# State-space block, Toeplitz mixing and gated LoRA feed-forward with layer norms

A Trainium2 kernel in Tile, and a series of changes to it. Each change is traced through the code, then its result is given.

A first scope runs the input normalisation, projections and state-space part and leaves its result in the DRAM tiles `first`. A second scope walks `HX` = 32 heads: each pass of `for h in range(HX)` builds Toeplitz convolutions on TensorE into the PSUM tiles `y0` and `y1`, contracts them with `cT` on VectorE, and carries on the gates, LoRA products and feed-forward of the heads before it. Heads 1 to 30 are taken two at a time by `Pair`, which forms a 2 by 2 block product from seven half products with operand sums `S[1]` to `S[4]` made on GpSimd. The last head is finished after the loop. Tile derives the semaphores from the accesses and from the `tc.add_manual_dep` calls in `wait_for`, and the pools' `bufs` counts, often 1, decide when a tile of a tag can be written again.

## The inputs

The reference program's inputs, by name, type and shape:

~~~text
x: float32 [16, 256, 512]
fside_S2_0: float32 [256]
ctx_2048: float32 [16, 256, 512]
L0_attn_w_norm: float32 [512]
L0_attn_W_in: float32 [2576, 512]
L0_attn_w_conv: float32 [1024, 1, 4]
L0_attn_dt_bias: float32 [16]
L0_attn_A_log: float32 [16]
L0_attn_W_h2i: float32 [1024, 16]
L0_attn_W_out: float32 [512, 1024]
L0_xattn_k: float32 [32, 512]
L0_ffn_W: float32 [512, 512]
L0_ffn_b: float32 [512]
L0_ffn_lora_A: float32 [8, 16, 512]
L0_ffn_lora_B: float32 [8, 512, 16]
L0_ffn_gate_w: float32 [8, 512]
L0_ffn_gate_b: float32 [8]
~~~

## The kernel

This version passes the check below. Parts that the changes do not touch are left out, as marked.

~~~python
from contextlib import ExitStack
import concourse.bass as bass
import concourse.tile as tile
from concourse import mybir
from concourse.masks import make_identity
from concourse._compat import with_exitstack
F32 = mybir.dt.float32
AF = mybir.ActivationFunctionType
ALU = mybir.AluOpType
AX = mybir.AxisListType
PSUM = bass.MemoryType.PSUM
P = 128
B, S, D = 16, 256, 512
KD = D // P
NTOK = B * S
DI = 1024
NI = DI // P
H1, NST = 16, 16
HT = H1 * NST // P
HH = P // NST
RMS_EPS = 1.1920929e-07
LN_EPS = 1e-05
GT = 512
TT = GT // P
GB = GT // S
NH = 8
HX = S // NH
NL = D // P
NE, R = 8, 16
HP = P // 2
BLOCKS_IN, SWAPPED_IN = (0, 1, 3, 2), (2, 3)
BLOCKS_OUT, SWAPPED_OUT = (1, 0, 2, 3), (1, 2)
GIVEN = ((2, 1), (3, 0), (2, 0), (3, 1), (3, 2))
FULL_AT = {(2, 1): 0, (1, 0): 0, (3, 0): 1, (2, 0): 2, (3, 1): 3, (3, 2): 4}
SHARED_AT, DIAGONAL_AT = 3, 5
NT, NC = 6, 6
FIRST = ((1, 0), (2, 0), (2, 1), (3, 0), (3, 1), (3, 2))
AHEAD = ((2, 0), (2, 1), (3, 0), (3, 1), (3, 2), (1, 0))
QUADRANTS = (
# ... lines 40 to 43 left out
ER = NE * R
NG = NE + ER
WARM = 8
def layer_norm_stats(nc, pool, nhalf, src, tag):
    st = pool.tile([P, 6], F32, tag=f"st_{tag}", name=f"st_{tag}")
    nc.vector.bn_stats(st, src)
    mv = pool.tile([P, 2], F32, tag=f"mv_{tag}", name=f"mv_{tag}")
    nc.vector.bn_aggr(mv, st)
    ve = pool.tile([P, 1], F32, tag=f"ve_{tag}", name=f"ve_{tag}")
    nc.vector.tensor_scalar_add(ve, mv[:, 1:2], LN_EPS)
    rs = pool.tile([P, 1], F32, tag=f"rs_{tag}", name=f"rs_{tag}")
    nc.gpsimd.tensor_tensor(rs, ve, nhalf[:, 0:1], ALU.pow)
    return mv, rs
# ... lines 57 to 81 left out
):
    nc = tc.nc
    const = ctx.enter_context(tc.tile_pool(name="const", bufs=1))
    ident = const.tile([P, P], F32, name="ident")
    make_identity(nc, ident)
    nhalf = const.tile([P, TT], F32, name="nhalf")
    nc.gpsimd.memset(nhalf, -0.5)
    ctx.enter_context(tc.manual_schedule())
    dram = ctx.enter_context(tc.tile_pool(name="dram", bufs=1, space=bass.MemoryType.DRAM))
    SH = S // P
    first = [dram.tile([B, P, D], F32, name=f"first{i}") for i in range(SH)]
    wp = ctx.enter_context(tc.tile_pool(name="w", bufs=1))
    big = ctx.enter_context(tc.tile_pool(name="big", bufs=2))
    q2 = ctx.enter_context(tc.tile_pool(name="q2", bufs=2))
    q3 = ctx.enter_context(tc.tile_pool(name="q3", bufs=3))
    ps_t = ctx.enter_context(tc.tile_pool(name="ps_t", bufs=2, space=PSUM))
    NQ, BQ = 2, B // 2
    def load_T(h):
        both = big.tile([P, NQ * NL * BQ * NH * NH + NT * P], F32, tag="big", name="kv")
        kv, T = both[:, 0 : NQ * NL * BQ * NH * NH], both[:, NQ * NL * BQ * NH * NH :]
        T = T.rearrange("p (k l) -> p k l", l=P)
        nc.sync.dma_start(T, toep[h])
        return kv.rearrange("p (q k b j i) -> p q (k b) j i", q=NQ, k=NL, j=NH, i=NH), T
    def load_c(h):
        cT = q3.tile([P, NQ, NC, BQ * NH], F32, tag="cT", name="cT")
        nc.sync.dma_start(cT, ctxT[h])
        return cT
    def load_v(h):
        vn = q3.tile([P, D], F32, tag="vn", name="vn", bufs=1)
        sh, hs = divmod(h, P // NH)
        nc.sync.dma_start(vn, first[sh][:, hs * NH : (hs + 1) * NH, :])
        return vn
    def turned_v(vn, pool, tag):
        tr = pool.tile([P, NQ, NL, BQ * NH], F32, tag=tag, name="tr")
        for k, blk in enumerate(BLOCKS_IN):
            nc.tensor.transpose(tr[:, :, k, :], vn[:, blk * P : (blk + 1) * P], ident)
        vT = q2.tile([P, NQ, NL, BQ * NH], F32, tag="vT", name="vT")
        kept = nc.scalar.copy(vT, tr)
        return vT, tr, kept
    def products(vT, cT, kv, q, ks=(0, NL // 2), kept=None):
        full = [P, NL * BQ // 2, NH, NH]
        for k in ks:
# ... lines 124 to 135 left out
    def wait_for(ins, other):
        tc.add_manual_dep(
# ... lines 138 to 144 left out
    with ExitStack() as s1:
        w1 = s1.enter_context(tc.tile_pool(name="w1", bufs=1))
        xp = s1.enter_context(tc.tile_pool(name="x1", bufs=2 * TT))
        p1 = s1.enter_context(tc.tile_pool(name="p1", bufs=1))
        p2 = s1.enter_context(tc.tile_pool(name="p2", bufs=2))
        gp = s1.enter_context(tc.tile_pool(name="gp", bufs=NI // 2))
        ps_s = s1.enter_context(tc.tile_pool(name="ps_s", bufs=2, space=PSUM))
        ps_mm = s1.enter_context(tc.tile_pool(name="ps_mm", bufs=4, space=PSUM))
# ... lines 153 to 155 left out
        def load_x(g):
            xs = []
            for t in range(TT):
                xt = xp.tile([P, D], F32, tag="xt", name="xt")
# ... lines 160 to 162 left out
        xnT = p1.tile([P, KD, GT], F32, name="xnT")
# ... lines 164 to 169 left out
        XT = [p1.tile([P, 2, S], F32, name=f"XT{i}") for i in range(4)]
        for i in range(4):
            Xs[f"T{i + 1}"] = XT[i]
        def load_xT(g, queue):
            queue.dma_start(xnT, xTg[:, :, g * GT : (g + 1) * GT])
        A11, A12, A22, S3, S1, S2, S4 = range(7)
        def first_token_sum(eng):
            eng.tensor_tensor(Xs["T1"], Xs["12"], Xs["11"], ALU.subtract)
        def other_token_sums(eng):
            eng.tensor_tensor(Xs["T2"], Xs["22"], Xs["T1"], ALU.subtract)
            eng.tensor_tensor(Xs["T3"], Xs["22"], Xs["12"], ALU.subtract)
            eng.tensor_tensor(Xs["T4"], Xs["21"], Xs["T2"], ALU.subtract)
# ... lines 182 to 188 left out
        wn = wp.tile([P, KD], F32, name="wn")
        nc.sync.dma_start(wn, w_norm)
        w_xi = big.tile([P, NI // 2, 7, 2, P], F32, tag="big", name="w_xi")
        w_z = big.tile([P, NI // 2, 7, 2, P], F32, tag="big", name="w_z")
# ... lines 193 to 199 left out
        wc = w1.tile([P, NI, 4], F32, name="wc")
        nc.sync.dma_start(wc, w_conv)
        w_dt = w1.tile([P, KD, 2 * H1], F32, name="w_dt")
        nc.sync.dma_start(w_dt, WdtT)
        dtb = w1.tile([P, 1], F32, name="dtb")
        nc.sync.dma_start(dtb, dt_bias.partition_broadcast(P // H1))
        A = w1.tile([P, 1], F32, name="A")
# ... lines 207 to 209 left out
        w_bc = w1.tile([P, 2, 7, 2, P], F32, name="w_bc")
        nc.sync.dma_start(w_bc[:, :, 0:4], Wbc)
        w_h = w1.tile([P, 2, 2, P], F32, name="w_h")
# ... lines 213 to 218 left out
        HC = NI // 2
        w_o = {}
        def load_w_o(r, j):
            t = w1.tile([P, HC, S], F32, tag=f"w_o{r}{j}", name="w_o")
            nc.sync.dma_start(
                t, WoutT.rearrange("(r c p) (j d) -> r j p c d", r=2, p=P, j=2)[r, j]
            )
            w_o[r, j] = [t[:, c, :] for c in range(HC)]
# ... lines 227 to 229 left out
        parts = [q2.tile([P, 2, S], F32, tag="vT", name="w_o_sum") for _ in range(2)]
        parts += [q3.tile([P, 3, S], F32, tag="cT", name="w_o_sum") for _ in range(3)]
# ... lines 232 to 249 left out
        xis = [p1.tile([P, GB, S + 3], F32, name=f"xi{i}") for i in range(4)]
        for t in xis:
            nc.gpsimd.memset(t[:, :, 0:3], 0.0)
        mean = w1.tile([P, 2, NST], F32, name="mean")
# ... lines 254 to 256 left out
        sel = w1.tile([P, HT, 2, 2 * H1], F32, name="sel")
        nc.gpsimd.memset(sel, 0.0)
        def bank():
            return ps_mm.tile([P, 512], F32, tag="mm", name="mm")
# ... lines 261 to 270 left out
        def begin_products(w, p, third):
            al, be = [
                ps_s.tile([P, 512], F32, tag="s", name="s") if third else bank() for _ in range(2)
            ]
            product(al[:, 0:S], w, p, A11, "11", start=True)
            return al, be
# ... lines 277 to 284 left out
        def first_sums(al, be, to):
            u = p2.tile([P, S], F32, tag="u", name="u", bufs=3)
# ... lines 287 to 291 left out
        def last_products(al, be, w, p):
            product(al[:, 0:S], w, p, A12, "21", upon=True)
            product(be[:, 0:S], w, p, S4, "22", upon=True)
            product(be[:, S:], w, p, A22, "T4", upon=True)
        def last_sums(al, be, u, to, func):
            nc.scalar.activation(to[0], al[:, 0:S], func)
            nc.vector.tensor_tensor(to[1], u, be[:, 0:S], ALU.add)
            nc.vector.tensor_tensor(to[2], u, be[:, S:], ALU.add)
        def rms(xs, both=False):
            n = len(xs)
            ss = p2.tile([P, TT], F32, tag="ss", name="ss")[:, 0:n]
            for t in range(n):
                sq = p2.tile([P, D], F32, tag="acc", name="sq", bufs=6)
# ... lines 305 to 310 left out
            ms = p2.tile([P, TT], F32, tag="ms", name="ms")[:, 0:n]
            nc.vector.tensor_scalar(ms, ss, 1.0 / D, RMS_EPS, ALU.mult, ALU.add)
            rstd = p2.tile([P, TT], F32, tag="rstd", name="rstd")[:, 0:n]
# ... lines 314 to 324 left out
        row = dram.tile([TT, P], F32, name="row")
        def to_dram(rstd):
            nc.sync.dma_start(row.rearrange("t p -> p t"), rstd)
            return p2.tile([P, GT], F32, tag="acc", name="rt", bufs=6)
        def load_along_tokens(rt):
            nc.sync.dma_start(
                rt, row.rearrange("t p -> (t p)").partition_broadcast(P)
            )
        def normed(rt, kcs=range(KD)):
            for kc in kcs:
                nc.vector.scalar_tensor_tensor(
                    xnT[:, kc, :], xnT[:, kc, :], wn[:, kc : kc + 1], rt, ALU.mult, ALU.mult
                )
        both = dram.tile([2, H1, GT], F32, name="both")
        def decays():
            d_lg = ps_t.tile([P, 2, P], F32, tag="tr", name="d_lg")
# ... lines 341 to 351 left out
            two = p1.tile([P, 2, P], F32, tag="two", name="two")
            e, u1 = [p1.tile([P, P], F32, tag=n, name=n) for n in ("e", "u1")]
# ... lines 354 to 379 left out
        def spread(x, ht):
            t = p2.tile([P, GT], F32, tag="spread", name="spread", bufs=3)
# ... lines 382 to 394 left out
        def idle(n):
            ps = bank()
            for _ in range(n):
                nc.tensor.matmul(ps[:, 0:P], ident, ident, start=True, stop=True)
        rt = ps_t.tile([P, GT], F32, tag="tr", name="rt")
# ... lines 400 to 423 left out
        def chunk_sum(w, cols):
            if cols == D:
                total = q3.tile([P, D], F32, tag="vn", name="w_sum", bufs=1)
            else:
                total = p1.tile([P, cols], F32, name="g_sum")
# ... lines 429 to 432 left out
        def centred(w, cols, total):
            ps = ps_t.tile([P, 512], F32, tag="tr", name="mw")
# ... lines 435 to 446 left out
        for g in range(groups):
# ... lines 448 to 453 left out
            def places(kind, p):
# ... lines 455 to 457 left out
                if kind == "z":
                    pair = gp.tile([P, 2, GT], F32, tag="zs", name="zs")
# ... lines 460 to 462 left out
                else:
                    two = [p2.tile([P, GT], F32, tag=kind, name=kind) for _ in range(2)]
# ... lines 465 to 467 left out
            def mixed(c):
                xi = xis[c % 4]
                acc = p2.tile([P, GB, S], F32, tag="acc", name="acc", bufs=6)
# ... lines 471 to 481 left out
            def head_means(ht):
                xm = ps_t.tile([P, GT], F32, tag="tr", name="xm")
# ... lines 484 to 492 left out
            def stepped(xm, dtS):
                m = p2.tile([P, GT], F32, tag="acc", name="m", bufs=6)
                nc.vector.tensor_tensor(m, xm, dtS, ALU.mult)
                return m
# ... lines 497 to 503 left out
            def outputs(ht):
                nc.vector.tensor_tensor(Bs[ht], Bs[ht], Cs[ht], ALU.mult)
# ... lines 506 to 512 left out
            def finish_products():
                kind, p, al, be, u, to = before
                last_products(al, be, kinds[kind], p)
# ... lines 516 to 529 left out
            for i, (kind, p) in enumerate(order):
# ... lines 531 to 548 left out
                if i == 9:
                    yps = ps_t.tile([P, S], F32, tag="tr", name="yps")
# ... lines 551 to 578 left out
                if i == 9:
                    yT = q3.tile([P, S], F32, tag="vn", name="yT", bufs=1)
# ... lines 581 to 606 left out
            def spread_heads(cc):
                pss = [
                    bank() if q < 2 else ps_t.tile([P, GT], F32, tag="tr", name="wh")
# ... lines 610 to 622 left out
            def gated(cc, pss):
                for q, ps in enumerate(pss):
                    b, k = divmod(q, 2)
                    z = zpairs[2 * cc + k][:, :, b * S : (b + 1) * S]
                    nc.vector.tensor_tensor(z, z, ps.rearrange("p (e s) -> p e s", e=2), ALU.mult)
# ... lines 628 to 635 left out
            def two_and_two(tiles):
                return [t[:, k, :] for t in tiles for k in range(2)]
            def out_sums(name, tiles, a, b, op):
                own[name] = two_and_two(tiles)
                for c in range(HC):
                    ins = nc.vector.tensor_tensor(own[name][c], own[a][c], own[b][c], op)
                return ins
            def acc_tiles():
                return [
                    p2.tile([P, 2, S], F32, tag="acc", name="z_sum", bufs=6) for _ in range(2)
                ]
# ... lines 647 to 656 left out
            def out_begin(n):
                al, be = [
                    bank() if n else ps_s.tile([P, 512], F32, tag="s", name="s")
# ... lines 660 to 664 left out
            def out_middle(n, al, be):
                out_product(be[:, 0:S], n, "S1", "T1", stop=True)
                out_product(al[:, S:], n, "S2", "T2", stop=True)
            def out_middle_sums(n, al, be):
                u = p2.tile([P, S], F32, tag="u", name="u", bufs=3)
# ... lines 670 to 723 left out
            else:
                finish_sums()
                gated(1, spread_heads(1))
                for n, t in enumerate((0, 2, 1, 3)):
                    ps = ps_s.tile([P, 512], F32, tag="s", name="s") if n in (0, 3) else bank()
# ... lines 729 to 750 left out
            if g == 0:
                skip_bc = wp.tile([P, S], F32, name="skip_bc")
                nc.sync.dma_start(skip_bc, skip.partition_broadcast(P))
                w_gl = wp.tile([P, KD, NG + 1], F32, name="w_gl")
                nc.gpsimd.memset(w_gl[:, :, NG:], 1.0 / D)
                nc.sync.dma_start(w_gl[:, :, 0:NG], WglT.rearrange("(k p) e -> p k e", p=P))
                w_f = wp.tile([P, KD, D], F32, name="w_f")
                nc.sync.dma_start(w_f, WffnT.rearrange("(k p) o -> p k o", p=P))
                b_bc = wp.tile([P, D], F32, name="b_bc")
                nc.sync.dma_start(b_bc, b_ffn.partition_broadcast(P))
                gb_bc = wp.tile([P, NE], F32, name="gb_bc")
                nc.sync.dma_start(gb_bc, gate_b.partition_broadcast(P))
                tri = wp.tile([P, NE, NE], F32, name="tri")
# ... lines 764 to 766 left out
                share = wp.tile([P, P], F32, name="share")
                nc.gpsimd.memset(share, 1.0 / D)
    with ExitStack() as s2:
        w2 = s2.enter_context(tc.tile_pool(name="w2", bufs=1, reuse_waits="tile"))
        p2 = s2.enter_context(tc.tile_pool(name="r2", bufs=2, reuse_waits="tile"))
        ps_b = s2.enter_context(
            tc.tile_pool(name="ps_b", bufs=1, space=PSUM, reuse_waits="tile")
        )
        ps_y = s2.enter_context(
            tc.tile_pool(name="ps_y", bufs=1, space=PSUM, reuse_waits="tile")
        )
        full = [P, NQ * NL * BQ, NH]
        def skip_sums(h, kv):
            sk = p2.tile(full, F32, tag="sk", name="sk")
            own = kv.rearrange("p q k j i -> p (q k) (j i)")[:, :, 0 : NH * NH : NH + 1]
            nc.gpsimd.tensor_tensor(
                sk,
                own,
                skip_bc[:, h * NH : (h + 1) * NH].unsqueeze(1).to_broadcast(full),
                ALU.mult,
            )
            return sk
        def skip_sum(sk):
            ws = p2.tile([P, NQ, NL * BQ], F32, tag="ws", name="ws")
            nc.vector.tensor_reduce(ws.rearrange("p q k -> p (q k)"), sk, AX.X, ALU.add)
            return ws
        def skip_term(cT, ws, behind):
            t = p2.tile([P, NQ, NL * BQ, NH], F32, tag="sk", name="t")
# ... lines 795 to 804 left out
        def with_residual(t, vT):
            o = p2.tile([P, NQ, NL, BQ * NH], F32, tag="o", name="o")
# ... lines 807 to 818 left out
        def new_y():
            return [
                ps_y.tile([P, 2, BQ * NH * NH], F32, tag=f"y{i}", name=f"y{i}") for i in range(2)
            ]
        def bank_of(y, lb):
            n = BLOCKS_OUT.index(lb)
            return y[2] if len(y) > 2 and lb == 2 else y[n // 2][:, n % 2, :]
        def moving(kv, q, mb):
            k = BLOCKS_IN.index(mb)
            return kv[:, q, k * BQ : (k + 1) * BQ].rearrange("p b j i -> p (b j i)")
        def prepared(kv, T):
            xs = p2.tile([P, NQ, BQ * NH * NH], F32, tag="xs", name="xs")
            Td = p2.tile([P, 2, P], F32, tag="Td", name="Td")
            def pair_sum(q):
                return nc.gpsimd.tensor_tensor(
                    xs[:, q], moving(kv, q, 0), moving(kv, q, 1), ALU.add
                )
            def differences():
                nc.gpsimd.tensor_tensor(
                    Td, T[:, 0:2], T[:, 2:4], ALU.subtract
                )
            return xs, Td, pair_sum, differences
        def seeded(y, T, xs, q, apart=False):
            seed = bank_of(y, 3)
            if apart:
                seed = ps_b.tile([P, BQ * NH * NH], F32, tag="al", name="yc")
            nc.tensor.matmul(seed, T[:, SHARED_AT, :], xs[:, q], start=True, stop=True)
            return seed
        def spread_seed(y, seed, apart=False):
            if apart:
                nc.scalar.copy(bank_of(y, 3), seed)
            for a, b in ((0, HP), (HP, 0)):
                nc.scalar.copy(bank_of(y, 2)[b : b + HP], seed[a : a + HP])
        def convolve(y, kv, T, Td, q, late=False, ahead=None, steps=()):
            begun = set() if late else {2, 3}
            def full(lb, mb, w):
                nc.tensor.matmul(
                    bank_of(y, lb),
                    w,
                    moving(kv, q, mb),
                    start=not late and lb not in begun,
                    stop=False,
                    skip_group_check=True,
                )
                begun.add(lb)
            def quadrant(lb, a, b):
                r, c = a ^ (lb in SWAPPED_IN), b ^ (lb in SWAPPED_OUT)
                start = lb not in begun and (lb, c) not in begun
                begun.add((lb, c))
                rows, cols = [slice(i * HP, (i + 1) * HP) for i in (r, c)]
                return nc.tensor.matmul(
                    bank_of(y, lb)[cols],
                    T[rows, DIAGONAL_AT, (b - a) * HP : (b - a + 1) * HP],
                    moving(kv, q, lb)[rows],
                    start=start,
                    stop=False,
                    skip_group_check=True,
                )
            if not late:
                full(1, 0, T[:, FULL_AT[1, 0], :])
                full(3, 2, T[:, FULL_AT[3, 2], :])
                full(3, 0, Td[:, 1, :])
                full(2, 1, Td[:, 0, :])
            begin = [quadrant(*e) for e in QUADRANTS[:4]]
            one = p2.tile([P, 1], F32, tag="one", name="one")
            seen = nc.scalar.copy(one, nhalf[:, 0:1])
            for ins in begin:
                wait_for(seen, ins)
            for e in QUADRANTS[4:8]:
                quadrant(*e)
            for e in QUADRANTS[8:]:
                wait_for(quadrant(*e), seen)
            if late:
                for n, (lb, mb) in enumerate(FIRST if ahead is None else AHEAD):
                    if n == 0 and ahead is not None:
                        ahead()
                    if n < len(steps):
                        steps[n]()
                    full(lb, mb, T[:, FULL_AT[lb, mb], :])
        def multiplied(y, cT, q, i):
            pr = p2.tile([P, P, NH], F32, tag="pr", name="pr")
            nc.vector.tensor_tensor(
                pr.rearrange("p (k b j) i -> p k b j i", k=2, j=NH),
                y[i].rearrange("p k (b j i) -> p k b j i", j=NH, i=NH),
                cT[:, q, 4 * i : 4 * i + 2].rearrange("p k (b i) -> p k b i", i=NH)
                .unsqueeze(3).to_broadcast([P, 2, BQ, NH, NH]),
                ALU.mult,
            )
            return pr
        def reduced(pr, red, q, i):
            nc.vector.tensor_reduce(
                red[:, q, 2 * i : 2 * i + 2, :].rearrange("p k t -> p (k t)"), pr, AX.X, ALU.add
            )
        def contract(y, cT, red, q, order):
            prs = [multiplied(y, cT, q, i) for i in order]
            for i, pr in zip(order, prs):
                reduced(pr, red, q, i)
        def centred_squares(src, total, tag, between=None):
            nm = p2.tile([P, 1], F32, tag=f"nm_{tag}", name=f"nm_{tag}")
# ... lines 918 to 921 left out
            else:
                nc.gpsimd.tensor_scalar(nm, total, -1.0 / D, None, ALU.mult)
            if between is not None:
                between()
            sq = p2.tile([P, D], F32, tag="sq", name="sq")
            var = p2.tile([P, 1], F32, tag=f"var_{tag}", name=f"var_{tag}")
            nc.scalar.activation(sq, src, AF.Square, bias=nm, accum_out=var)
            rs = p2.tile([P, 1], F32, tag=f"rs_{tag}", name=f"rs_{tag}")
            nc.gpsimd.tensor_scalar(var, var, 1.0 / D, LN_EPS, ALU.mult, ALU.add)
            nc.gpsimd.tensor_tensor(rs, var, nhalf[:, 0:1], ALU.pow)
            return nm, rs
        def gates(gl, rs, room):
            seen, rank = [room[:, 2 * NE * NE + n * NE :][:, 0:NE] for n in range(2)]
            lg = p2.tile([P, NE], F32, tag="lg", name="lg")
            for to in (seen, lg):
                nc.vector.scalar_tensor_tensor(to, gl[:, 0:NE], rs, gb_bc, ALU.mult, ALU.add)
            nm = p2.tile([P, 1], F32, tag="nm", name="nm")
            nc.vector.tensor_reduce(nm, lg, AX.X, ALU.max, negate=True)
            ex = p2.tile([P, NE], F32, tag="ex", name="ex")
            nc.scalar.activation(ex, lg, AF.Exp, bias=nm)
            sq = [P, NE, NE]
            own = lg.unsqueeze(2).to_broadcast(sq)
            other = seen.unsqueeze(1).to_broadcast(sq)
            cmp = room[:, 0 : 2 * NE * NE].rearrange("p (a two b) -> p a two b", two=2, b=NE)
            nc.vector.tensor_tensor(cmp[:, :, 1, :], other, own, ALU.is_equal)
            nc.vector.tensor_tensor(cmp[:, :, 0, :], other, own, ALU.is_gt)
            nc.vector.tensor_tensor(cmp[:, :, 1, :], cmp[:, :, 1, :], tri, ALU.mult)
            nc.vector.tensor_reduce(rank, cmp, AX.XY, ALU.add)
            den = p2.tile([P, 1], F32, tag="den", name="den")
            nc.vector.scalar_tensor_tensor(
                ex, rank, 1.5, ex, ALU.is_lt, ALU.mult, accum_out=den
            )
            nc.vector.reciprocal(den, den)
            xa = p2.tile([P, NE, R], F32, tag="xa", name="xa")
            nc.vector.scalar_tensor_tensor(
                xa,
                gl[:, NE:NG].rearrange("p (e r) -> p e r", r=R),
                den,
                ex.unsqueeze(2).to_broadcast([P, NE, R]),
                ALU.mult,
                ALU.mult,
            )
            return xa
        def finish(h, parts, rs, between=None):
            x3 = p2.tile([P, D], F32, tag="x3", name="x3")
            total = p2.tile([P, len(parts)], F32, tag=f"sum_c{len(parts)}", name="sum_c")
            for n, (cols, ps, own) in enumerate(parts):
                nc.vector.scalar_tensor_tensor(
                    x3[:, cols], ps, rs, own, ALU.mult, ALU.add, accum_out=total[:, n : n + 1]
                )
            nm, rs = centred_squares(x3, total, "c", between)
            nb = p2.tile([P, 1], F32, tag="nb", name="nb")
            nc.gpsimd.tensor_tensor(nb, nm, rs, ALU.mult)
            return h, x3, nb, rs
        def store(h, x3, nb, rs):
            res = p2.tile([P, D], F32, tag="res", name="res")
            nc.scalar.activation(res, x3, AF.Identity, bias=nb, scale=rs)
            nc.sync.dma_start(out[h * P : (h + 1) * P, :], res)
        w_lb = w2.tile([ER, D], F32, name="w_lb")
# ... lines 981 to 987 left out
        def ahead():
            vT_ahead.append(turned_v(vns.pop(0), ps_t, "tr"))
            vns.append(load_v(2))
            cTs.append(load_c(2))
        def squares(o_l):
            sq = p2.tile([P, D], F32, tag="sq", name="sq")
            nc.scalar.activation(sq, o_l.rearrange("p k t -> p (k t)"), AF.Square)
            def folded():
                for n in (D // 2, D // 4):
                    nc.gpsimd.tensor_tensor(sq[:, 0:n], sq[:, 0:n], sq[:, n : 2 * n], ALU.add)
            return sq[:, 0:P], folded
        def products_with_gates(o_l, sq):
            gl = ps_t.tile([P, D], F32, tag="tr", name="gl")
            for kc in range(KD):
                nc.tensor.matmul(
                    gl[:, 0 : NG + 1], o_l[:, kc, :], w_gl[:, kc, :],
                    start=(kc == 0), stop=(kc == KD - 1),
                )
            last = nc.tensor.matmul(
                gl[:, NG + 1 : NG + 2], sq, share[:, 0:1],
                start=True, stop=True, skip_group_check=True,
            )
            m2 = p2.tile([P, 1], F32, tag="m2", name="m2")
            wait_for(nc.scalar.activation(m2, gl[:, NG : NG + 1], AF.Square), last)
            return gl, m2
        def spread_of(gl, m2):
            var = p2.tile([P, 1], F32, tag="var_b", name="var_b")
            nc.vector.scalar_tensor_tensor(
                var, gl[:, NG + 1 : NG + 2], LN_EPS, m2, ALU.add, ALU.subtract
            )
            rs = p2.tile([P, 1], F32, tag="rs_h", name="rs_h", bufs=4)
            nc.gpsimd.tensor_tensor(rs, var, nhalf[:, 0:1], ALU.pow)
            return rs
        def turned_gates(xa, room):
            xat = room[0:ER, 0:P]
            nc.tensor.transpose(xat, xa.rearrange("p e r -> p (e r)"), ident)
            xaT = p2.tile([ER, P], F32, tag="xaT", name="xaT")
            nc.scalar.copy(xaT, xat)
            return xaT
        HD = D // 2
        LO, HI, ALL = slice(0, HD), slice(HD, D), slice(0, D)
        XAT = slice(D - P, D)
        def lora(ps, xaT, cols, start=False):
            nc.tensor.matmul(
                ps[:, cols], xaT, w_lb[:, cols], start=start, stop=True, skip_group_check=True
            )
        def feed_forward(base, o_l, kcs, first=False):
            for kc in kcs:
                nc.tensor.matmul(
# ... lines 1037 to 1039 left out
        def corner(k, n):
            return w_f[:, 2 * k : 2 * k + 2, n * HD : (n + 1) * HD]
        Tw = w2.tile([P, 4, 2, HD], F32, name="Tw")
# ... lines 1043 to 1057 left out
        class Pair:
            def __init__(self, f, o_l):
                self.f, self.o = f, [o_l]
                self.rs, self.xaT = [], []
                self.S = {}
            def half(self, head, k):
                return self.o[head][:, 2 * k : 2 * k + 2, :]
            def sums(self, n, one, other, op):
                S = p2.tile([P, 2, P], F32, tag=f"S{n}", name="S", bufs=1)
                nc.gpsimd.tensor_tensor(S, one, other, op)
                self.S[n] = S
            def sums_first(self):
                self.sums(1, self.half(1, 0), self.half(1, 1), ALU.add)
                self.sums(3, self.half(0, 0), self.half(1, 0), ALU.subtract)
            def sums_second(self):
                self.sums(2, self.S[1], self.half(0, 0), ALU.subtract)
            def sums_third(self):
                self.sums(4, self.half(0, 1), self.S[2], ALU.subtract)
            def first(self):
                self.al = ps_b.tile([P, D], F32, tag="al", name="al")
                self.be = ps_b.tile([P, D], F32, tag="be", name="be")
                half_product(self.al[:, LO], self.half(0, 0), corner(0, 0), True)
                self.u = p2.tile([P, HD], F32, tag="u", name="u", bufs=1)
                nc.scalar.copy(self.u, self.al[:, LO])
            def third_and_fifth(self):
                half_product(self.be[:, HI], self.S[3], Tw[:, 2], True)
                half_product(self.be[:, LO], self.S[1], Tw[:, 0])
            def sixth(self):
                half_product(self.al[:, HI], self.S[2], Tw[:, 1])
            def second(self):
                half_product(self.al[:, LO], self.half(0, 1), corner(1, 0))
            def common(self):
                u, m = self.u, p2.tile([P, HD], F32, tag="m", name="m", bufs=1)
                nc.vector.tensor_tensor(u, u, self.al[:, HI], ALU.add)
                nc.vector.tensor_tensor(m, u, self.be[:, HI], ALU.add)
                nc.vector.tensor_tensor(m, m, self.be[:, LO], ALU.add)
                self.m = m
            def scaled(self, what, head, cols, name):
                to = p2.tile([P, HD], F32, tag=name, name=name, bufs=1)
                nc.gpsimd.tensor_scalar(to, what, self.rs[head], None, ALU.mult)
                nc.gpsimd.tensor_tensor(to, to, b_bc[:, cols], ALU.add)
                return to
            def scaled_first(self):
                self.own = {1: self.scaled(self.u, 0, HI, "ua")}
            def scaled_others(self):
                self.own[2] = self.scaled(self.u, 1, LO, "ub")
                self.own[3] = self.scaled(self.m, 1, HI, "mb")
            def fourth(self):
                half_product(self.be[:, LO], self.S[4], corner(1, 1))
            def seventh(self):
                half_product(self.be[:, HI], self.half(1, 1), Tw[:, 3])
            def lora_of_first(self):
                lora(self.al, self.xaT[0], LO)
                nc.tensor.matmul(
                    self.be[:, LO], self.xaT[0], w_lb[:, HI], start=False, stop=True,
                    skip_group_check=True,
                )
            def lora_of_second(self):
                nc.tensor.matmul(
                    self.be[:, HI], self.xaT[1], w_lb[:, LO], start=False, stop=True,
                    skip_group_check=True,
                )
                lora(self.al, self.xaT[1], HI, True)
            def parts(self, head):
                if head == 0:
                    return (LO, self.al[:, LO], b_bc[:, LO]), (HI, self.be[:, LO], self.own[1])
                return (LO, self.be[:, HI], self.own[2]), (HI, self.al[:, HI], self.own[3])
            def finish(self, head, between=None):
                return finish(self.f + head, self.parts(head), self.rs[head], between)
        last, alone, turning = None, None, None
        pair, closing, ready = None, None, None
        for h in range(HX):
            nxt, ff, f = h + 1 < HX, last is not None, h - 1
            second = ff and f > 0 and f % 2 == 0
            (kv, T), cT, vT = kvs.pop(0), cTs.pop(0), vT_next
            xs, Td, _, _ = more_next
            if ff:
                o_f, red_f, y_f, cT_f = last
                order = (1, 0)
                prs = [multiplied(y_f, cT_f, 1, i) for i in order]
            y = new_y()
            if h:
                if nxt:
                    v_after = turned_v(vns.pop(0), ps_t, "tr")
                    kvs.append(load_T(h + 1))
                    if h + 2 < HX:
                        vns.append(load_v(h + 2))
                        cTs.append(load_c(h + 2))
                opened = pair if pair is not None and len(pair.o) == 2 else None
                if alone is not None:
                    feed_forward(alone[0], alone[1], (2, 3))
                if opened is not None:
                    opened.sixth()
                if closing is not None:
                    closing.seventh()
                xaT = turned_gates(*turning) if turning is not None else None
                if pair is not None:
                    pair.xaT.append(xaT)
                seed = seeded(y, T, xs, 0, h == 1)
                spread_seed(y, seed, h == 1)
                if ready is not None:
                    store(*ready)
                    ready = None
                if alone is not None:
                    lora(alone[0], xaT, ALL)
                if opened is not None:
                    opened.second()
                if closing is not None:
                    closing.lora_of_second()
            if h < 2:
                weight_differences((3, 1) if h == 0 else (2, 4))
            if ff:
                for i, pr in zip(order, prs):
                    reduced(pr, red_f, 1, i)
                o_l = p2.tile([P, NL, P], F32, tag="ol", name="ol", bufs=3)
# ... lines 1173 to 1177 left out
                )
                sq, folded = squares(o_l)
                if alone is not None:
                    base, _, rs_f = alone
                    ready = finish(0, ((ALL, base, b_bc),), rs_f, folded)
                    alone = None
                elif closing is not None:
                    ready = closing.finish(1, folded)
                    closing = None
                else:
                    folded()
                if pair is not None and len(pair.o) == 2:
                    pair.common()
                    closing, pair = pair, None
                if second:
                    pair.o.append(o_l)
                    pair.sums_first()
                    if not nxt:
                        pair.sums_second()
                        pair.sums_third()
            red = p2.tile([P, NQ, NL, BQ * NH], F32, tag="red", name="red")
            convolve(y, kv, T, Td, 0, late=h == 0, ahead=None if h else ahead)
            if h == 0:
                v_after = vT_ahead[0]
            ws = skip_sum(sk_next)
            behind = None
            if nxt:
                kv_n, T_n = kvs[0]
                cT_n, (vT_next, v_n, kept) = cTs[0], v_after
# ... lines 1207 to 1210 left out
            else:
                prs = []
                products(v_n, cT_n, kv_n, 0, (0,), kept)
                prs = [multiplied(y, cT, 0, i) for i in (1, 0)]
                behind = products(v_n, cT_n, kv_n, 0, (NL // 2,), kept)
                for i, pr in zip((1, 0), prs):
                    reduced(pr, red, 0, i)
            y = new_y()
            o = with_residual(skip_term(cT, ws, behind), vT)
            if ff:
                gl, m2 = products_with_gates(o_l, sq)
                if second:
                    pair.first()
                if closing is not None:
                    closing.fourth()
                    closing.scaled_first()
                if not nxt:
                    pair.sixth()
                rs = spread_of(gl, m2)
                if second and nxt:
                    pair.sums_second()
                if f == 0:
                    base = ps_b.tile([P, D], F32, tag="al", name="base")
                    feed_forward(base, o_l, (0,), True)
            if nxt:
                seed = seeded(y, T, xs, 1, h == 0)
            if ff:
                if f == 0:
                    feed_forward(base, o_l, (1,))
                    alone = base, o_l, rs
                elif second:
                    pair.third_and_fifth()
                else:
                    pair = Pair(f, o_l)
                if f:
                    pair.rs.append(rs)
                if closing is not None:
                    closing.lora_of_first()
            if ready is not None:
                store(*ready)
                ready = None
            if nxt:
                spread_seed(y, seed, h == 0)
            if nxt:
                products(v_n, cT_n, kv_n, 1)
                more_next = prepared(kv_n, T_n)
                more_next[2](0)
                more_next[3]()
                sk_next = skip_sums(h + 1, kv_n)
                more_next[2](1)
            if ff:
                if second and nxt:
                    pair.sums_third()
                if not nxt:
                    pair.common()
                turning = gates(gl, rs, gl[:, NG + 2 :]), gl[:, XAT]
            if nxt:
                convolve(y, kv, T, Td, 1)
                if closing is not None:
                    ready = closing.finish(0, closing.scaled_others)
            else:
                pair.scaled_first()
                pair.scaled_others()
                y.append(ps_t.tile([P, BQ * NH * NH], F32, tag="tr", name="y2"))
            last = (o, red, y, cT)
        o_f, red_f, y_f, cT_f = last
        o_l = {}
        def contracted(src, ks):
            n = len(ks)
            pr = p2.tile([P, P, NH], F32, tag="pr", name="pr")
            pr = pr[:, 0 : n * BQ * NH]
            cs = 0 if ks[0] < 2 else 2
            cs = slice(ks[0] + cs, ks[0] + cs + n)
            nc.vector.tensor_tensor(
                pr.rearrange("p (k b j) i -> p k b j i", k=n, j=NH),
                src.rearrange("p k (b j i) -> p k b j i", j=NH, i=NH),
                cT_f[:, 1, cs].rearrange("p k (b i) -> p k b i", i=NH)
                .unsqueeze(3).to_broadcast([P, n, BQ, NH, NH]),
                ALU.mult,
            )
            ks = slice(ks[0], ks[0] + n)
            nc.vector.tensor_reduce(
                red_f[:, 1, ks, :].rearrange("p k t -> p (k t)"), pr, AX.X, ALU.add
            )
            summed(1, ks)
        def summed(q, ks):
            for k in range(ks.start, ks.stop):
                if k not in o_l:
                    o_l[k] = p2.tile([P, NQ, BQ * NH], F32, tag=f"ol{k}", name="ol", bufs=1)
            for k in range(ks.start, ks.stop):
                nc.vector.tensor_tensor(
                    o_l[k][:, q, :], o_f[:, q, k, :], red_f[:, q, k, :], ALU.add
                )
        def own(k):
            return o_l[k].rearrange("p q t -> p (q t)")
        def norms_and_gates(*ks):
            for k in ks:
                nc.tensor.transpose(tr[:, k, :], own(k), ident)
            for k in ks:
                nc.tensor.matmul(
                    gl[:, 0:NG], own(k), w_gl[:, k, 0:NG], start=(k == 0), stop=(k == 3),
                    skip_group_check=True,
                )
        def feed(k):
            nc.tensor.matmul(
                base, own(k), w_f[:, k, :], start=(k == 0), stop=False, skip_group_check=True
            )
        def turn():
            pair.xaT.append(turned_gates(*turning))
            pair.fourth()
            summed(0, slice(0, NL))
            contracted(y_f[0], (0, 1))
        ready = []
        def rest():
            ready.append(pair.finish(0))
            pair.seventh()
            pair.lora_of_second()
        convolve(
            y_f, kv, T, Td, 1, True, steps=(pair.second, turn, pair.lora_of_first, rest)
        )
        tr = ps_t.tile([P, KD, P], F32, tag="tr", name="tr")
        base = ps_y.tile([P, 2, D], F32, tag="y0", name="y0")[:, 0, :]
        contracted(y_f[2].unsqueeze(1), (2,))
        gl = ps_t.tile([P, D], F32, tag="tr", name="gl")
        contracted(y_f[1][:, 1:2, :], (3,))
        norms_and_gates(0, 1)
        feed(0)
        norms_and_gates(2, 3)
        for k in (1, 2, 3):
            feed(k)
        _, rs = layer_norm_stats(nc, p2, nhalf, tr.rearrange("p c l -> p (c l)"), "b")
        xaT = turned_gates(gates(gl, rs, gl[:, NG:]), gl[:, XAT])
        nc.tensor.matmul(base, xaT, w_lb, start=False, stop=True, skip_group_check=True)
        store(*ready[0])
        store(*pair.finish(1))
        x3 = p2.tile([P, D], F32, tag="x3", name="x3")
        nc.vector.scalar_tensor_tensor(x3, base, rs, b_bc, ALU.mult, ALU.add)
        mv, rs = layer_norm_stats(nc, p2, nhalf, x3, "c")
        nc.vector.tensor_scalar(x3, x3, mv[:, 0:1], rs, ALU.subtract, ALU.mult)
        nc.sync.dma_start(out[(HX - 1) * P : HX * P, :], x3)
def kernel(**inputs):
# ... lines 1352 to 1356 left out
    def places(blk, swapped):
        return blk * P + (np.arange(P) + (HP if blk in swapped else 0)) % P
# ... lines 1359 to 1368 left out
    toep = kpad[:, np.where(lags < 0, 0, lags + P)]
    order_in = np.concatenate([places(i, SWAPPED_IN) for i in range(NL)])
    rows_out = np.concatenate([places(i, SWAPPED_OUT) for i in BLOCKS_OUT])
    ctx = a["ctx_2048"].reshape(2, B // 2, HX, NH, D)
    blocks = [places(1, SWAPPED_OUT)] + [places(i, SWAPPED_IN) for i in BLOCKS_IN]
    blocks.append(places(3, SWAPPED_OUT))
    ctxT = np.stack([ctx[..., i] for i in blocks]).transpose(3, 5, 1, 0, 2, 4)
    W_in = a["L0_attn_W_in"]
    def pairs(w):
        w = w.reshape(-1, 2, P, 2, 2, P).transpose(5, 0, 1, 3, 4, 2)
        return np.stack([w[:, :, 0, 0], w[:, :, 0, 1], w[:, :, 1, 1], w[:, :, 1, 0]], axis=2)
# ... lines 1380 to 1404 left out
    for name, v in given.items():
        v = np.ascontiguousarray(v)
        arrays[f"in_{name}"] = v
        args.append(
            nc.dram_tensor(f"in_{name}", v.shape, mybir.dt.from_np(v.dtype), kind="ExternalInput").ap()
        )
    args.append(nc.dram_tensor("out_0", (NTOK, D), F32, kind="ExternalOutput").ap())
# ... lines 1412 to 1417 left out
~~~

## The check

Each version is built for the chip and then run in the instruction-level simulator with its race detector on. The run must end, and the outputs must be finite and agree with the reference within bounds. A version can fail by a data race (a PSUM bank conflict among them), a semaphore race, a deadlock, NaN or inf, wrong values, a read of memory that it has not written, or a refusal by the build. The simulator fills memory that was never written with NaN and refuses most reads of bytes that still belong to an earlier tile. Tile gives a tile its slot at its first write; tiles of one tag take their slots in the order in which the code first writes them, while other ready work may be reordered; a deadlock over slots is found when the kernel is built.

## Change 1, to the kernel above

~~~diff
--- before.py
+++ after.py
@@ -1192,9 +1192,6 @@
                 if second:
                     pair.o.append(o_l)
                     pair.sums_first()
-                    if not nxt:
-                        pair.sums_second()
-                        pair.sums_third()
             red = p2.tile([P, NQ, NL, BQ * NH], F32, tag="red", name="red")
             convolve(y, kv, T, Td, 0, late=h == 0, ahead=None if h else ahead)
             if h == 0:
@@ -1224,10 +1221,8 @@
                 if closing is not None:
                     closing.fourth()
                     closing.scaled_first()
-                if not nxt:
-                    pair.sixth()
                 rs = spread_of(gl, m2)
-                if second and nxt:
+                if second:
                     pair.sums_second()
                 if f == 0:
                     base = ps_b.tile([P, D], F32, tag="al", name="base")
@@ -1259,21 +1254,34 @@
                 sk_next = skip_sums(h + 1, kv_n)
                 more_next[2](1)
             if ff:
-                if second and nxt:
+                if second:
                     pair.sums_third()
-                if not nxt:
-                    pair.common()
+                if closing is not None:
+                    closing.scaled_others()
                 turning = gates(gl, rs, gl[:, NG + 2 :]), gl[:, XAT]
             if nxt:
                 convolve(y, kv, T, Td, 1)
                 if closing is not None:
-                    ready = closing.finish(0, closing.scaled_others)
+                    ready = closing.finish(0)
             else:
+                pair.sixth()
+                pair.common()
                 pair.scaled_first()
                 pair.scaled_others()
                 y.append(ps_t.tile([P, BQ * NH * NH], F32, tag="tr", name="y2"))
+                def turn():
+                    pair.xaT.append(turned_gates(*turning))
+                    pair.fourth()
+                def rest():
+                    pair.seventh()
+                    pair.lora_of_second()
+                convolve(
+                    y, kv, T, Td, 1, True,
+                    steps=(pair.second, turn, pair.lora_of_first, rest),
+                )
             last = (o, red, y, cT)
         o_f, red_f, y_f, cT_f = last
+        tr = ps_t.tile([P, KD, P], F32, tag="tr", name="tr")
         o_l = {}
         def contracted(src, ks):
             n = len(ks)
@@ -1315,23 +1323,12 @@
             nc.tensor.matmul(
                 base, own(k), w_f[:, k, :], start=(k == 0), stop=False, skip_group_check=True
             )
-        def turn():
-            pair.xaT.append(turned_gates(*turning))
-            pair.fourth()
-            summed(0, slice(0, NL))
-            contracted(y_f[0], (0, 1))
-        ready = []
-        def rest():
-            ready.append(pair.finish(0))
-            pair.seventh()
-            pair.lora_of_second()
-        convolve(
-            y_f, kv, T, Td, 1, True, steps=(pair.second, turn, pair.lora_of_first, rest)
-        )
-        tr = ps_t.tile([P, KD, P], F32, tag="tr", name="tr")
-        base = ps_y.tile([P, 2, D], F32, tag="y0", name="y0")[:, 0, :]
+        summed(0, slice(0, NL))
+        contracted(y_f[0], (0, 1))
+        base, gl = [new_y()[0][:, n, :] for n in range(2)]
+        ready = [pair.finish(0)]
         contracted(y_f[2].unsqueeze(1), (2,))
-        gl = ps_t.tile([P, D], F32, tag="tr", name="gl")
+        ready.append(pair.finish(1))
         contracted(y_f[1][:, 1:2, :], (3,))
         norms_and_gates(0, 1)
         feed(0)
@@ -1340,9 +1337,9 @@
             feed(k)
         _, rs = layer_norm_stats(nc, p2, nhalf, tr.rearrange("p c l -> p (c l)"), "b")
         xaT = turned_gates(gates(gl, rs, gl[:, NG:]), gl[:, XAT])
+        for one in ready:
+            store(*one)
         nc.tensor.matmul(base, xaT, w_lb, start=False, stop=True, skip_group_check=True)
-        store(*ready[0])
-        store(*pair.finish(1))
         x3 = p2.tile([P, D], F32, tag="x3", name="x3")
         nc.vector.scalar_tensor_tensor(x3, base, rs, b_bc, ALU.mult, ALU.add)
         mv, rs = layer_norm_stats(nc, p2, nhalf, x3, "c")
~~~

The change moves the last late `convolve` into the loop's final pass, forms `S[2]` and `S[4]` later there, runs `closing.scaled_others()` earlier, takes `base` and `gl` from `new_y()`, and finishes both heads before storing. Two things are to be checked: whether `S[2]` and `S[4]` are written before `sixth` and `fourth` read them, and whether `base` and `gl` can both hold PSUM under tag `y0`.

The last pass has `h` = 31, `f` = 30 and `second` true. There `pair.sums_second()` follows `spread_of(gl, m2)`, and `pair.sums_third()` stands under the next `if second:`. `pair.sixth()` comes later, in the `else:` branch, and `pair.fourth()` later still, in `turn`. Each matmul therefore finds its sum already written in code order, and Tile makes it wait for the GpSimd write. This place holds.

`new_y()` stands inside the comprehension, so it runs twice and makes two `y0` tiles: `base` is half 0 of one, `gl` half 1 of the other. `ps_y` has `bufs=1`, one `y0` slot. `contracted(y_f[0], (0, 1))` frees it, and `norms_and_gates(0, 1)` takes it by writing `gl`.

`feed(0)` next writes `base` and finds 0 slots free. `gl` is let go only after `norms_and_gates(2, 3)`, `gates` and `turned_gates`. Under `tc.manual_schedule()` those matmuls stand behind `feed(0)` on TensorE, whose MATMULs start in program order by the Trainium skill's TensorE page. `feed(0)` waits for the release and the release waits behind `feed(0)`: a deadlock.

Verdict: it deadlocks.

Result: the version deadlocked.

~~~text
DeadlockException: Deadlock detected!
Tile y0_10196 (needed by I-10240, InstMatmult from kernel.py::1323) is waiting for a slot of tag 'y0' (without tag= or offset=, a tile's tag is its name) of pool 'ps_y' (bufs=1); all of that tag's slots are held by y0_10198.
If the tiles on a line above must be live at the same time, raise bufs= for their tag or give some of them another tag.
  line 1409, in kernel: with tile.TileContext(nc) as tc:
~~~

## Change 2, to the kernel above

~~~diff
--- before.py
+++ after.py
@@ -1224,10 +1224,8 @@
                 if closing is not None:
                     closing.fourth()
                     closing.scaled_first()
-                if not nxt:
-                    pair.sixth()
                 rs = spread_of(gl, m2)
-                if second and nxt:
+                if second:
                     pair.sums_second()
                 if f == 0:
                     base = ps_b.tile([P, D], F32, tag="al", name="base")
@@ -1259,21 +1257,34 @@
                 sk_next = skip_sums(h + 1, kv_n)
                 more_next[2](1)
             if ff:
-                if second and nxt:
+                if second:
                     pair.sums_third()
-                if not nxt:
-                    pair.common()
+                if closing is not None:
+                    closing.scaled_others()
                 turning = gates(gl, rs, gl[:, NG + 2 :]), gl[:, XAT]
             if nxt:
                 convolve(y, kv, T, Td, 1)
                 if closing is not None:
-                    ready = closing.finish(0, closing.scaled_others)
+                    ready = closing.finish(0)
             else:
+                pair.sixth()
+                pair.common()
                 pair.scaled_first()
                 pair.scaled_others()
                 y.append(ps_t.tile([P, BQ * NH * NH], F32, tag="tr", name="y2"))
+                def turn():
+                    pair.xaT.append(turned_gates(*turning))
+                    pair.fourth()
+                def rest():
+                    pair.seventh()
+                    pair.lora_of_second()
+                convolve(
+                    y, kv, T, Td, 1, True,
+                    steps=(pair.second, turn, pair.lora_of_first, rest),
+                )
             last = (o, red, y, cT)
         o_f, red_f, y_f, cT_f = last
+        tr = ps_t.tile([P, KD, P], F32, tag="tr", name="tr")
         o_l = {}
         def contracted(src, ks):
             n = len(ks)
@@ -1315,23 +1326,13 @@
             nc.tensor.matmul(
                 base, own(k), w_f[:, k, :], start=(k == 0), stop=False, skip_group_check=True
             )
-        def turn():
-            pair.xaT.append(turned_gates(*turning))
-            pair.fourth()
-            summed(0, slice(0, NL))
-            contracted(y_f[0], (0, 1))
-        ready = []
-        def rest():
-            ready.append(pair.finish(0))
-            pair.seventh()
-            pair.lora_of_second()
-        convolve(
-            y_f, kv, T, Td, 1, True, steps=(pair.second, turn, pair.lora_of_first, rest)
-        )
-        tr = ps_t.tile([P, KD, P], F32, tag="tr", name="tr")
-        base = ps_y.tile([P, 2, D], F32, tag="y0", name="y0")[:, 0, :]
+        summed(0, slice(0, NL))
+        contracted(y_f[0], (0, 1))
+        first_y = ps_y.tile([P, 2, D], F32, tag="y0", name="y0")
+        base, gl = [first_y[:, n, :] for n in range(2)]
+        ready = [pair.finish(0)]
         contracted(y_f[2].unsqueeze(1), (2,))
-        gl = ps_t.tile([P, D], F32, tag="tr", name="gl")
+        ready.append(pair.finish(1))
         contracted(y_f[1][:, 1:2, :], (3,))
         norms_and_gates(0, 1)
         feed(0)
@@ -1340,9 +1341,9 @@
             feed(k)
         _, rs = layer_norm_stats(nc, p2, nhalf, tr.rearrange("p c l -> p (c l)"), "b")
         xaT = turned_gates(gates(gl, rs, gl[:, NG:]), gl[:, XAT])
+        for one in ready:
+            store(*one)
         nc.tensor.matmul(base, xaT, w_lb, start=False, stop=True, skip_group_check=True)
-        store(*ready[0])
-        store(*pair.finish(1))
         x3 = p2.tile([P, D], F32, tag="x3", name="x3")
         nc.vector.scalar_tensor_tensor(x3, base, rs, b_bc, ALU.mult, ALU.add)
         mv, rs = layer_norm_stats(nc, p2, nhalf, x3, "c")
~~~

The change moves the last late `convolve` into the loop, places `base` and `gl` in one `first_y` tile, and calls `sums_second` and `sums_third` at later points, keeping the earlier last-pass calls. Two things are to be checked: whether the repeated `S2` and `S4` tiles get their single slots without a circular wait, and whether `first_y` takes the `y0` slot only after `contracted(y_f[0], (0, 1))` has read it.

Tags `S2` and `S4` have `bufs=1`, and the last pass now writes each twice. The first `S2` tile has one reader, the first `sums_third`, because `sixth` stands in the `else:` branch behind both rounds. The first `S4` tile has none. The second `S2` write waits for that `sums_third`, and the second `S4` write for the first `S4` write; all are earlier GpSimd instructions. `self.S[2]` and `self.S[4]` are rebound, so `sixth` and `fourth` read second tiles computed from the same `S[1]` and halves. No wait points forward.

`y_f[0]` is the second `y0` tile of pass 31. Its last reader is the multiply in `contracted(y_f[0], (0, 1))`, which needs the `convolve` inside the loop and other earlier work, but nothing later. `first_y` is first written later, by the `gl` matmul of `norms_and_gates(0, 1)`, so its slot wait points backward. Tag `tr` has 2 slots; the loop's last `gl` and `y2` hold them, and both are last read before `norms_and_gates(0, 1)` writes the tail's `tr`.

`first_y` spans 2 × 512 × 4 = 4096 bytes, two banks. The Trainium skill's PSUM page limits a start flag's clearing to its 2 KiB bank, so the interleaved groups of `base` and `gl` stay apart.

Verdict: it passes the check.

Result: the version passed the check.

## Change 3, on top of change 2

~~~diff
--- before.py
+++ after.py
@@ -1192,9 +1192,6 @@
                 if second:
                     pair.o.append(o_l)
                     pair.sums_first()
-                    if not nxt:
-                        pair.sums_second()
-                        pair.sums_third()
             red = p2.tile([P, NQ, NL, BQ * NH], F32, tag="red", name="red")
             convolve(y, kv, T, Td, 0, late=h == 0, ahead=None if h else ahead)
             if h == 0:
~~~

The change removes the calls of `sums_second` and `sums_third` that directly follow `sums_first` in the last pass, leaving the later calls under `if second:`. Two things are to be checked: whether `S[2]` and `S[4]` are still written before `sixth` and `fourth` read them, and whether the `S[1]` and `o_l` data that the remaining calls read is still held then.

In pass 31 `f` is 30, so `second` is true and the two remaining calls both run. `pair.sums_second()` stands after `spread_of(gl, m2)`, and `pair.sums_third()` in a later `if ff:` block. `pair.sixth()`, which reads `S[2]`, is the first call of the `else:` branch behind them. `pair.fourth()`, which reads `S[4]`, runs in `turn`, the second of the `steps` in the `convolve` after that. Both reads follow their GpSimd writes, and nothing between writes `S[2]` or `S[4]`, so this place holds.

`sums_second` reads `S[1]` and `half(0, 0)`; `sums_third` reads `half(0, 1)` and `S[2]`. Tag `S1` has one slot, and only `sums_first` writes it; its call in pass 31 is the last one.

The loop's `ol` tag has `bufs=3`. Pass 31 makes the last such tile, for head 30, and heads 29 and 30 hold their slots past these calls, since `pair.second()` and `pair.seventh()` read them later; the tail's tiles use tags `ol0` to `ol3`. The swap `closing, pair = pair, None` needs `len(pair.o) == 2` and is tested before the append, when the length is 1, so `pair` stays the same object. The operands are still held.

Verdict: it passes the check.

Result: the version passed the check.

## Change 4, on top of change 3

~~~diff
--- before.py
+++ after.py
@@ -1338,9 +1338,9 @@
             feed(k)
         _, rs = layer_norm_stats(nc, p2, nhalf, tr.rearrange("p c l -> p (c l)"), "b")
         xaT = turned_gates(gates(gl, rs, gl[:, NG:]), gl[:, XAT])
-        for one in ready:
-            store(*one)
         nc.tensor.matmul(base, xaT, w_lb, start=False, stop=True, skip_group_check=True)
+        store(*ready[0])
+        store(*pair.finish(1))
         x3 = p2.tile([P, D], F32, tag="x3", name="x3")
         nc.vector.scalar_tensor_tensor(x3, base, rs, b_bc, ALU.mult, ALU.add)
         mv, rs = layer_norm_stats(nc, p2, nhalf, x3, "c")
~~~

The change replaces the loop that stores both entries of `ready` with a store of `ready[0]` and a store of a fresh `pair.finish(1)`, both after the last `base` matmul. Two things are to be checked: whether the operands of `pair.parts(1)` still hold their values at the second `finish(1)`, and whether its new `x3`, `rs_c` and `nb` tiles get slots without a circular wait.

`pair.parts(1)` names `be[:, HI]`, `own[2]`, `al[:, HI]` and `own[3]`, and `finish` adds `rs[1]`. Tags `al` and `be` have one slot each in `ps_b`, and the tail writes its `base` in `first_y`, so no newer tile claims them. Tags `ub` and `mb` are written only by `scaled_others`, last called inside the loop, and the last `rs_h` tile is that of pass 31. The first `finish(1)` only reads these operands, so the second computes the same rows.

Tags `x3`, `rs_c` and `nb` have 2 slots from pool `r2`. `finish(0)` and the first `finish(1)` fill them. The new `x3`, `rs_c` and `nb` take the places of the first `finish(1)`, which is never stored: its `x3` is read last by its own `AF.Square`, its `rs_c` by the `nb` product, and its `nb` by nothing. The final `x3` and the `rs_c` of `layer_norm_stats` take the places of `finish(0)`, whose last reader is the activation of `store(*ready[0])`, written before them. Every wait points backward.

`ready[1]` is never stored, but the second `finish(1)` carries the same head, 30. Heads 29, 30 and 31 reach `out` once each.

Verdict: it passes the check.

Result: the version passed the check.

## Change 5, on top of change 3

~~~diff
--- before.py
+++ after.py
@@ -941,7 +941,7 @@
             nc.scalar.activation(ex, lg, AF.Exp, bias=nm)
             sq = [P, NE, NE]
             own = lg.unsqueeze(2).to_broadcast(sq)
-            other = seen.unsqueeze(1).to_broadcast(sq)
+            other = lg.unsqueeze(1).to_broadcast(sq)
             cmp = room[:, 0 : 2 * NE * NE].rearrange("p (a two b) -> p a two b", two=2, b=NE)
             nc.vector.tensor_tensor(cmp[:, :, 1, :], other, own, ALU.is_equal)
             nc.vector.tensor_tensor(cmp[:, :, 0, :], other, own, ALU.is_gt)
~~~

The change makes `other`, the first operand of the two comparisons in `gates`, a view of `lg` in SBUF instead of `seen` in PSUM. Two things are to be checked: whether `lg` holds the same values as `seen` when `is_equal` and `is_gt` read it, and whether the remaining write to `seen`, now without a reader, leaves `cmp`, `rank` and the rest of `gl` intact.

The loop `for to in (seen, lg):` issues one `scalar_tensor_tensor` per target with the same inputs, `gl[:, 0:NE]`, `rs` and `gb_bc`, and the same two operations. `seen` is a slice of an F32 PSUM tile and `lg` an F32 SBUF tile, so each element has equal bits in both. `own` was already a view of `lg`, so both comparisons already depend on its write, and Tile makes them wait for it. Both inputs now lie in one SBUF tile that starts at partition 0, hence in one quadrant, and neither comes from PSUM. `other` therefore supplies the same numbers.

With `room` starting at `NG + 2` = 138 in the loop, `cmp` covers columns 138 to 265 of `gl`, `seen` 266 to 273 and `rank` 274 to 281. In the tail `room` starts at 136 and each range moves down by 2. The products read later as `gl[:, NE:NG]` are columns 8 to 135, and `XAT` is 384 to 511. The write to `seen` touches none of these. It needs no reader to complete, and the tile's release only counts it as one more access.

Verdict: it passes the check.

Result: the version passed the check.
